# A change to a kernel

A Trainium2 kernel in Tile for eight cores. Each change is traced through the code before it is run; then its result is given, and at the end why.

## The inputs

From the reference program:

~~~python
kernel_name = 'mk_flamingo_gated_d1_seqx_r8_82ab09'
~~~

The reference program's inputs, by name, type and shape, before any split over the cores:

~~~text
x: bfloat16 [8, 128, 256]
ctx_2048: bfloat16 [8, 128, 256]
g_xattn: bfloat16 [1]
g_ffn: bfloat16 [1]
L0_xattn_Wq: bfloat16 [128, 128]
L0_xattn_bq: bfloat16 [128]
L0_xattn_Wk: bfloat16 [128, 128]
L0_xattn_bk: bfloat16 [128]
L0_xattn_Wv: bfloat16 [128, 128]
L0_xattn_bv: bfloat16 [128]
L0_xattn_Wo: bfloat16 [128, 128]
L0_xattn_bo: bfloat16 [128]
L0_ffn_w_router: bfloat16 [256, 32]
L0_ffn_corr_bias: bfloat16 [32]
L0_ffn_gate_w: bfloat16 [32, 256, 176]
L0_ffn_up_w: bfloat16 [32, 256, 176]
L0_ffn_down_w: bfloat16 [32, 176, 256]
L0_ffn_sh_gate_w: bfloat16 [256, 352]
L0_ffn_sh_up_w: bfloat16 [256, 352]
L0_ffn_sh_down_w: bfloat16 [352, 256]
~~~

## The kernel

This version passes the check below.

~~~python
import numpy as np
from concourse import bass, mybir
from concourse.libnrt import (
    PhysicalAddress,
    get_dma_mask_from_physical,
    logical_to_physical_core_id,
)
from concourse.masks import make_identity
BF = mybir.dt.bfloat16
F32 = mybir.dt.float32
F16 = mybir.dt.float16
I32 = mybir.dt.int32
ACT = mybir.ActivationFunctionType
ALU = mybir.AluOpType
AX = mybir.AxisListType
ET = mybir.EngineType
PE, POOL = ET.PE, ET.Pool
B, C, T = 8, 128, 256
NH, KC = 16, 8
SCALE = 1.0 / np.sqrt(KC)
E, M = 32, 176
NG, EG = 4, 8
NJ = EG * M // 128
EPS = 1e-5
def input_shard_spec():
    core = ("core_a", "core_b", "hbm")
    return {"x": (core, None, None), "ctx_2048": (core, None, None)}
def softmax_true_max(tc, nc, rot, psb, ident, hbf, q, kk, va, o_f):
    with tc.For_i(0, NH) as h:
        qm = rot.tile([128, T], F16, name="qm")
        nc.vector.tensor_scalar(
            out=qm[:], in0=q[:], scalar1=hbf[:, bass.ds(h, 1)], scalar2=None, op0=ALU.mult
        )
        for tt in range(2):
            f_ps = psb.tile([128, T], F32, name="f_ps", tag="b")
            nc.tensor.matmul(f_ps[:], qm[:, tt * 128 : (tt + 1) * 128], kk[:], start=True, stop=True)
            nm = rot.tile([128, 1], F32, name="nm")
            nc.vector.reduce_max(out=nm[:], in_=f_ps[:], axis=AX.X)
            nc.vector.tensor_scalar(out=nm[:], in0=nm[:], scalar1=-float(SCALE), scalar2=None, op0=ALU.mult)
            fp = rot.tile([128, T], BF, name="fp")
            nc.scalar.activation(fp[:], f_ps[:], ACT.Exp, scale=float(SCALE), bias=nm[:])
            ft_ps = psb.tile([128, 2, 128], BF, name="ft_ps", tag="b")
            ft = rot.tile([128, 2, 128], BF, name="ft")
            for s in range(2):
                nc.tensor.transpose(ft_ps[:, s, :], fp[:, s * 128 : (s + 1) * 128], ident[:])
            nc.vector.tensor_copy(out=ft[:], in_=ft_ps[:])
            vh = rot.tile([128, 2, KC + 1], F16, name="vh")
            nc.vector.tensor_copy(out=vh[:, :, None, :], in_=va[:, :, bass.ds(h, 1), :])
            po = psb.tile([128, KC + 1], F32, name="po", tag="b")
            for s in range(2):
                nc.tensor.matmul(po[:], ft[:, s, :], vh[:, s, :], start=(s == 0), stop=(s == 1))
            nc.vector.tensor_copy(out=o_f[:, tt, bass.ds(h, 1), :], in_=po[:, None, :])
def kernel(tc, ins, outs):
    nc = tc.nc
    out = outs[0]
    A = "L0_xattn_"
    F = "L0_ffn_"
    with (
        nc.allow_non_contiguous_dma("bias columns"),
        tc.sbuf_pool(name="const", bufs=1) as const,
        tc.sbuf_pool(name="wts", bufs=1) as wts,
        tc.sbuf_pool(name="work", bufs=1) as work,
        tc.sbuf_pool(name="rot", bufs=6) as rot,
        tc.psum_pool(name="psb", bufs=5) as psb,
        tc.psum_pool(name="psm", bufs=1) as psm,
        tc.psum_pool(name="psx", bufs=1) as psx,
        tc.manual_schedule(engines={ET.PE, ET.Activation, ET.DVE, ET.Pool, ET.SP}),
    ):
        x_sb = work.tile([128, T], BF, name="x_sb")
        c_sb = work.tile([128, T], BF, name="c_sb")
        w4 = work.tile([128, 4, 128], BF, name="w4")
        bcol = work.tile([128, 4], BF, name="bcol")
        bk_b = work.tile([128, 1], BF, name="bk_b")
        bq_b = work.tile([128, 1], BF, name="bq_b")
        nc.scalar.preload_act_table_set("natural_log_exp_and_others")
        gts = work.tile([128, 2], BF, name="gts")
        cb_b = work.tile([128, E], BF, name="cb_b")
        wr_b = work.tile([128, 2, E], BF, name="wr_b")
        shg = wts.tile([128, 2, 352], BF, name="shg")
        shu = wts.tile([128, 2, 352], BF, name="shu")
        shd = wts.tile([128, 3, 256], BF, name="shd")
        gs_, us_, gw, uw, dw = [], [], [], [], []
        for g in range(NG):
            gs_.append(wts.tile([128, EG, 2, M], BF, name=f"gs{g}"))
            us_.append(wts.tile([128, EG, 2, M], BF, name=f"us{g}"))
            gw.append(wts.tile([128, 2, EG, M], BF, name=f"gw{g}"))
            uw.append(wts.tile([128, 2, EG, M], BF, name=f"uw{g}"))
            dw.append(wts.tile([128, NJ, 256], BF, name=f"dw{g}"))
        def load_gu(stage, g, nm):
            es = slice(g * EG, (g + 1) * EG)
            nc.sync.dma_start(out=stage[g][:], in_=ins[F + nm][es].rearrange("e (p k) m -> p e k m", k=2))
        def load_d(g):
            es = slice(g * EG, (g + 1) * EG)
            nc.sync.dma_start(
                out=dw[g][:],
                in_=ins[F + "down_w"][es].rearrange("e m h -> (e m) h").rearrange("(p j) h -> p j h", j=NJ),
            )
        nc.sync.dma_start(out=x_sb[:], in_=ins["x"][0])
        nc.sync.dma_start(out=w4[:, 0, :], in_=ins[A + "Wk"][:, :])
        nc.sync.dma_start(out=w4[:, 1, :], in_=ins[A + "Wq"][:, :])
        nc.sync.dma_start(out=c_sb[:], in_=ins["ctx_2048"][0])
        nc.sync.dma_start(out=w4[:, 2, :], in_=ins[A + "Wv"][:, :])
        load_gu(gs_, 0, "gate_w")
        nc.sync.dma_start(out=w4[:, 3, :], in_=ins[A + "Wo"][:, :])
        nc.sync.dma_start(out=wr_b[:], in_=ins[F + "w_router"].rearrange("(k p) e -> p k e", k=2))
        nc.sync.dma_start(out=cb_b[:], in_=ins[F + "corr_bias"][None, :].to_broadcast((128, E)))
        nc.sync.dma_start(out=bcol[:, 2:3], in_=ins[A + "bv"][:, None])
        nc.sync.dma_start(out=bcol[:, 3:4], in_=ins[A + "bo"][:, None])
        load_gu(us_, 0, "up_w")
        nc.sync.dma_start(out=shg[:], in_=ins[F + "sh_gate_w"].rearrange("(p k) m -> p k m", k=2))
        nc.sync.dma_start(out=shu[:], in_=ins[F + "sh_up_w"].rearrange("(p k) m -> p k m", k=2))
        nc.sync.dma_start(
            out=shd[:, 0:2, :], in_=ins[F + "sh_down_w"][0:256].rearrange("(a p) h -> p a h", a=2)
        )
        nc.sync.dma_start(out=shd[:96, 2, :], in_=ins[F + "sh_down_w"][256:352])
        for g in range(1, NG):
            load_gu(gs_, g, "gate_w")
            load_gu(us_, g, "up_w")
            load_d(g - 1)
        load_d(NG - 1)
        nc.gpsimd.dma_start(out=bk_b[:], in_=ins[A + "bk"][:, None])
        ident = const.tile([128, 128], BF, name="ident")
        make_identity(nc, ident[:])
        nc.gpsimd.dma_start(out=bq_b[:], in_=ins[A + "bq"][:, None])
        nc.gpsimd.dma_start(out=gts[:, 0:1], in_=ins["g_xattn"][None, :].to_broadcast((128, 1)))
        nc.gpsimd.dma_start(out=gts[:, 1:2], in_=ins["g_ffn"][None, :].to_broadcast((128, 1)))
        every = work.tile([128, B, T], BF, name="every")
        nc.gpsimd.memset(every[:], 0.0)
        for g in range(NG):
            nc.gpsimd.tensor_copy(out=gw[g][:].rearrange("p k e m -> p e k m"), in_=gs_[g][:])
            nc.gpsimd.tensor_copy(out=uw[g][:].rearrange("p k e m -> p e k m"), in_=us_[g][:])
        eps_c = const.tile([128, 1], F32, name="eps_c")
        nc.vector.memset(eps_c[:], EPS)
        ones = const.tile([128, 128], BF, name="ones")
        nc.vector.memset(ones[:], 1.0)
        va = work.tile([128, 2, NH, KC + 1], F16, name="va")
        nc.vector.memset(va[:], 1.0)
        safe = work.tile([NH, 2], BF, name="safe")
        nc.vector.memset(safe[:], 1.0)
        def ln_scale(st, nm):
            mv = work.tile([128, 2], F32, name=nm + "mv")
            rs = work.tile([128, 1], F32, name=nm + "rs")
            nc.vector.bn_aggr(out=mv[:], in_=st)
            nc.scalar.activation(rs[:], mv[:, 1:2], ACT.Ln, bias=eps_c[:])
            nc.scalar.activation(rs[:], rs[:], ACT.Exp, scale=-0.5)
            return mv, rs
        mask1 = const.tile([128, 4], F32, name="mask1")
        nc.vector.reduce_sum(
            out=mask1[:], in_=ident[:].rearrange("p (i j r) -> p j i r", i=4, j=4, r=8), axis=AX.XY
        )
        st1 = work.tile([128, 6], F32, name="st1")
        nc.vector.bn_stats(out=st1[:], in_=x_sb[:])
        mv1, rs1 = ln_scale(st1[:], "l1")
        mask = const.tile([128, 4, 128], F16, name="mask")
        nc.vector.tensor_copy(out=mask[:], in_=mask1[:, :, None].to_broadcast((128, 4, 128)))
        wT = work.tile([128, 4, 128], BF, name="wT")
        def w_transpose(i, pool, tag):
            w_ps = pool.tile([128, 128], BF, name="w_ps", tag=tag)
            nc.tensor.transpose(w_ps[:], w4[:, i, :], ident[:])
            nc.vector.tensor_copy(out=wT[:, i, :], in_=w_ps[:])
        H2 = [slice(0, 128), slice(128, 256)]
        w_transpose(0, psb, "b")
        bkq = work.tile([128, 2], F32, name="bkq")
        nc.vector.tensor_copy(out=bkq[:, 0:1], in_=bk_b[:])
        wq_ps = psb.tile([128, 128], BF, name="wq_ps", tag="b")
        nc.tensor.transpose(wq_ps[:], w4[:, 1, :], ident[:])
        nc.scalar.copy(out=wT[:, 1, :], in_=wq_ps[:])
        xn = work.tile([128, T], F16, name="xn")
        kk = work.tile([128, T], F16, name="kk")
        q = work.tile([128, T], F16, name="q")
        km = work.tile([128, 4, T], F16, name="km")
        k_ps = [psb.tile([128, 128], F32, name=f"k_ps{s}", tag="b") for s in range(2)]
        q_ps = [psb.tile([128, 128], F32, name=f"q_ps{s}", tag="b") for s in range(2)]
        for s in range(2):
            nc.tensor.matmul(k_ps[s][:], wT[:, 0, :], c_sb[:, H2[s]], start=True, stop=True)
        for s in range(2):
            nc.vector.tensor_scalar(
                out=xn[:, H2[s]], in0=x_sb[:, H2[s]], scalar1=mv1[:, 0:1], scalar2=rs1[:],
                op0=ALU.subtract, op1=ALU.mult,
            )
            if s == 0:
                nc.vector.tensor_copy(out=bkq[:, 1:2], in_=bq_b[:])
            nc.tensor.matmul(q_ps[s][:], wT[:, 1, :], xn[:, H2[s]], start=True, stop=True)
        for s in range(2):
            nc.scalar.activation(kk[:, H2[s]], k_ps[s][:], ACT.Identity, bias=bkq[:, 0:1])
            nc.scalar.activation(q[:, H2[s]], q_ps[s][:], ACT.Identity, bias=bkq[:, 1:2])
            nc.vector.tensor_tensor(
                out=km[:, :, H2[s]], in0=mask[:], in1=kk[:, None, H2[s]].to_broadcast((128, 4, 128)), op=ALU.mult
            )
        pT = work.tile([128, 2, 2, NH, 128], BF, name="pT")
        def qk(sc, tt, s, i, j):
            nc.tensor.matmul(
                sc[:, j, :], km[32 * i : 32 * i + 32, j, H2[s]], q[32 * i : 32 * i + 32, H2[tt]],
                start=True, stop=True,
            )
        def expo(sc, tt, s, i, j0=0, j1=4):
            nc.scalar.activation(
                pT[:, tt, s, 4 * i + j0 : 4 * i + j1, :], sc[:, j0:j1, :], ACT.Exp, scale=float(SCALE)
            )
        def scores(tt, s, i):
            sc = psb.tile([128, 4, 128], F32, name="sc", tag="b")
            for j in range(4):
                qk(sc, tt, s, i, j)
            expo(sc, tt, s, i)
        def pv(o_ps, tt, i):
            for h in range(4 * i, 4 * i + 4):
                for s in range(2):
                    nc.tensor.matmul(
                        o_ps[:, h, :], pT[:, tt, s, h, :], va[:, s, h, :], start=(s == 0), stop=(s == 1)
                    )
        for j0 in (0, 2):
            sc = psb.tile([128, 4, 128], F32, name="sc", tag="b")
            for j in (j0, j0 + 1):
                qk(sc, 0, 0, 0, j)
            expo(sc, 0, 0, 0, j0, j0 + 2)
        for i in range(1, 4):
            scores(0, 0, i)
        hb = const.tile([128, NH], BF, name="hb")
        nc.vector.reduce_max(out=hb[:], in_=ident[:].rearrange("p (h r) -> p h r", r=KC), axis=AX.X)
        hbf = const.tile([128, NH], F32, name="hbf")
        nc.vector.tensor_copy(out=hbf[:], in_=hb[:])
        identh = const.tile([128, 128], F16, name="identh")
        nc.vector.tensor_copy(out=identh[:], in_=ident[:])
        sq = work.tile([128, 2, T], BF, name="sq")
        nc.vector.tensor_tensor(out=sq[:, 0, :], in0=q[:], in1=q[:], op=ALU.mult)
        w_transpose(2, psb, "b")
        nc.vector.tensor_tensor(out=sq[:, 1, :], in0=kk[:], in1=kk[:], op=ALU.mult)
        scores(0, 1, 0)
        v_ps = psm.tile([128, 2, 128], F32, name="v_ps", tag="m")
        for s in range(2):
            nc.tensor.matmul(v_ps[:, s, :], c_sb[:, H2[s]], wT[:, 2, :], start=True, stop=True)
        for s in range(2):
            nc.vector.tensor_copy(out=va[:, s, :, 0:KC], in_=v_ps[:, s, :].rearrange("p (h k) -> p h k", h=NH))
        tg = const.tile([128, 2], F32, name="tg")
        for i in range(1, 4):
            scores(0, 1, i)
        nc.scalar.activation(tg[:], gts[:], ACT.Exp, scale=2.0)
        w_transpose(3, psb, "b")
        scores(1, 0, 0)
        x2_ps = [psx.tile([128, 128], F32, name="x2_ps0", tag="x0"), None]
        o_ps0 = psx.tile([128, NH, KC + 1], F32, name="o_ps0", tag="x1")
        st2 = work.tile([128, 2, 6], F32, name="st2")
        oT = [work.tile([128, 128], F16, name=f"oT{tt}") for tt in range(2)]
        o_sbs = [work.tile([128, NH, KC], F16, name=f"o_sb{tt}") for tt in range(2)]
        def residual(tt):
            nc.tensor.matmul(x2_ps[tt][:], ident[:], x_sb[:, H2[tt]], start=True, stop=False)
        def normalize(tt, o, pool, tag):
            rec = work.tile([128, NH], F32, name="rec")
            nc.vector.reciprocal(out=rec[:], in_=o[:, :, KC])
            o_sb = o_sbs[tt]
            nc.vector.scalar_tensor_tensor(
                out=o_sb[:], in0=o[:, :, 0:KC], scalar=tg[:, 0:1],
                in1=rec[:, :, None].to_broadcast((128, NH, KC)), op0=ALU.mult, op1=ALU.mult,
            )
            if tt == 1:
                bn2(0)
            oT_ps = pool.tile([128, 128], F16, name="oT_ps", tag=tag)
            nc.tensor.transpose(oT_ps[:], o_sb[:].rearrange("p h k -> p (h k)"), identh[:])
            nc.vector.tensor_copy(out=oT[tt][:], in_=oT_ps[:])
        def project(tt):
            nc.tensor.matmul(x2_ps[tt][:], wT[:, 3, :], oT[tt][:], start=False, stop=True)
        def bn2(tt):
            nc.vector.bn_stats(out=st2[:, tt, :], in_=x2_ps[tt][:])
        n_ps = psm.tile([NH, 2, T], F32, name="n_ps", tag="m")
        nc.tensor.matmul(n_ps[:], hb[:], sq[:], start=True, stop=True)
        nmax = work.tile([NH, 2], F32, name="nmax")
        nc.vector.reduce_max(out=nmax[:], in_=n_ps[:], axis=AX.X)
        nc.vector.tensor_scalar(
            out=safe[:, 0:1], in0=nmax[:, 0:1], scalar1=nmax[:, 1:2], scalar2=float((60.0 / SCALE) ** 2),
            op0=ALU.mult, op1=ALU.is_le,
        )
        scores(1, 0, 1)
        scores(1, 0, 2)
        nc.vector.tensor_scalar(out=tg[:], in0=tg[:], scalar1=1.0, scalar2=None, op0=ALU.add)
        nc.vector.reciprocal(out=tg[:], in_=tg[:])
        nc.vector.tensor_scalar(out=tg[:], in0=tg[:], scalar1=-2.0, scalar2=1.0, op0=ALU.mult, op1=ALU.add)
        for i in range(2):
            pv(o_ps0, 0, i)
        scores(1, 0, 3)
        scores(1, 1, 0)
        c_ps = psm.tile([1, 1], F32, name="c_ps", tag="m")
        nc.tensor.matmul(c_ps[:], safe[:, 0:1], safe[:, 1:2], start=True, stop=True)
        safe_i = work.tile([1, 1], I32, name="safe_i")
        nc.vector.tensor_copy(out=safe_i[:], in_=c_ps[:])
        scores(1, 1, 1)
        scores(1, 1, 2)
        for i in range(2, 4):
            pv(o_ps0, 0, i)
        scores(1, 1, 3)
        residual(0)
        o_ps1 = psm.tile([128, NH, KC + 1], F32, name="o_ps1", tag="m")
        pv(o_ps1, 1, 0)
        normalize(0, o_ps0[:], psb, "b")
        pv(o_ps1, 1, 1)
        cnt = nc.values_load(safe_i[0:1, 0:1], min_val=0, max_val=16)
        for i in range(2, 4):
            pv(o_ps1, 1, i)
        with tc.If(cnt < 16, preferred_fallthrough_block=False):
            o_f = work.tile([128, 2, NH, KC + 1], F32, name="o_f")
            softmax_true_max(tc, nc, rot, psb, ident, hbf, q, kk, va, o_f)
            nc.vector.tensor_copy(out=o_ps1[:], in_=o_f[:, 1])
            normalize(0, o_f[:, 0], psb, "b")
        project(0)
        x2_ps[1] = psx.tile([128, 128], F32, name="x2_ps1", tag="x1")
        residual(1)
        xr_ps = psb.tile([128, 2, 128], BF, name="xr_ps", tag="b")
        for tt in range(2):
            nc.tensor.transpose(xr_ps[:, tt, :], x_sb[:, H2[tt]], ident[:])
        xr = work.tile([128, 2, 128], BF, name="xr")
        nc.scalar.copy(out=xr[:], in_=xr_ps[:])
        cs_ps = psb.tile([128, E], F32, name="cs_ps", tag="b")
        for tt in range(2):
            nc.tensor.matmul(cs_ps[:], ones[:], wr_b[:, tt, :], start=(tt == 0), stop=(tt == 1))
        cs = work.tile([128, E], F32, name="cs")
        nc.scalar.copy(out=cs[:], in_=cs_ps[:])
        normalize(1, o_ps1[:], psb, "b")
        ow_ps = psb.tile([128, E], F32, name="ow_ps", tag="b")
        for tt in range(2):
            nc.tensor.matmul(
                ow_ps[:], o_sbs[tt][:].rearrange("p h k -> p (h k)"), wr_b[:, tt, :],
                start=(tt == 0), stop=(tt == 1),
            )
        ow = work.tile([128, E], F16, name="ow")
        nc.scalar.copy(out=ow[:], in_=ow_ps[:])
        project(1)
        bn2(1)
        def keep_busy(n, width):
            for _ in range(n):
                nc.tensor.matmul(
                    busy[:, :width], gw[0][:, 0].rearrange("p e m -> p (e m)")[:, 0:128],
                    gs_[0][:].rearrange("p e k m -> p (e k m)")[:, 0:width], start=True, stop=True,
                )
        busy = psb.tile([128, 512], F32, name="busy", tag="b")
        keep_busy(1, 512)
        lg_ps = psm.tile([128, E + 1], F32, name="lg_ps", tag="m")
        for tt in range(2):
            nc.tensor.matmul(lg_ps[:, 0:E], xr[:, tt, :], wr_b[:, tt, :], start=(tt == 0), stop=False)
        nc.tensor.matmul(lg_ps[:, 0:E], wT[:, 3, :], ow[:], start=False, stop=True)
        nc.tensor.matmul(lg_ps[:, E : E + 1], wT[:, 3, :], bcol[:, 2:3], start=True, stop=True)
        keep_busy(2, 512)
        keep_busy(1, 256)
        mv2, rs2 = ln_scale(st2[:], "l2")
        warm = work.tile([128, 1], F32, name="warm")
        nc.scalar.activation(warm[:], rs2[:], ACT.Silu)
        x2c = work.tile([128, T], F16, name="x2c")
        for tt in range(2):
            nc.vector.tensor_scalar(
                out=x2c[:, H2[tt]], in0=x2_ps[tt][:], scalar1=mv2[:, 0:1], scalar2=None, op0=ALU.subtract
            )
        diag = work.tile([128, 128], F16, name="diag")
        nc.vector.tensor_scalar(out=diag[:], in0=identh[:], scalar1=rs2[:], scalar2=None, op0=ALU.mult)
        nlg = work.tile([128, E], F32, name="nlg")
        nc.vector.scalar_tensor_tensor(
            out=nlg[:], in0=cs[:], scalar=mv2[:, 0:1], in1=lg_ps[:, 0:E], op0=ALU.mult, op1=ALU.subtract
        )
        nrs = work.tile([128, 1], F32, name="nrs")
        nc.vector.tensor_scalar(out=nrs[:], in0=rs2[:], scalar1=-0.5, scalar2=None, op0=ALU.mult)
        th = work.tile([128, E], F32, name="th")
        nc.scalar.activation(th[:], nlg[:], ACT.Tanh, scale=nrs[:])
        boe = work.tile([128, 1], F32, name="boe")
        nc.vector.tensor_scalar(out=boe[:], in0=lg_ps[:, E : E + 1], scalar1=bcol[:, 3:4], scalar2=None, op0=ALU.add)
        boe2 = work.tile([128, 1], F32, name="boe2")
        nc.vector.tensor_tensor(out=boe2[:], in0=boe[:], in1=tg[:, 0:1], op=ALU.mult)
        htg = const.tile([128, 1], F32, name="htg")
        nc.vector.tensor_scalar(out=htg[:], in0=tg[:, 1:2], scalar1=0.5, scalar2=None, op0=ALU.mult)
        cbp = work.tile([128, E], F32, name="cbp")
        nc.vector.tensor_scalar(out=cbp[:], in0=cb_b[:], scalar1=0.5, scalar2=None, op0=ALU.add)
        xT_ps = [psb.tile([128, 128], F32, name=f"xT_ps{k}", tag="b") for k in range(2)]
        xT = work.tile([128, 2, 128], F16, name="xT")
        for k in range(2):
            nc.tensor.matmul(
                xT_ps[k][:], x2c[:].rearrange("p (h k) -> p k h", k=2)[:, k, :], diag[:], start=True, stop=True
            )
        y_ps = [psx.tile([128, 128], F32, name=f"y_ps{tt}", tag=f"x{tt}") for tt in range(2)]
        for tt in range(2):
            nc.tensor.matmul(y_ps[tt][:], ident[:], x_sb[:, H2[tt]], start=True, stop=False)
            nc.tensor.matmul(y_ps[tt][:], wT[:, 3, :], oT[tt][:], start=False, stop=False)
        for k in range(2):
            nc.vector.tensor_copy(out=xT[:, k, :], in_=xT_ps[k][:])
        n_down = [0]
        total = 3 + NG * NJ
        def spans(n, widths):
            out_, a = [], 0
            while a < n:
                b = a
                while b < n and widths[b] == widths[a]:
                    b += 1
                out_.append((widths[a], slice(a, b)))
                a = b
            return out_
        def gu(js, widths, lhs_g, lhs_u, cbg=None, evac=False, scale=1.0):
            n = len(js)
            g_ps = psb.tile([128, 4, 128], F32, name="g_ps", tag="b")
            u_ps = psb.tile([128, 4, 128], F32, name="u_ps", tag="b")
            for ps_, lhs in ((g_ps, lhs_g), (u_ps, lhs_u)):
                for a, j in enumerate(js):
                    for k in range(2):
                        nc.tensor.matmul(
                            ps_[: widths[a], a, :], lhs(k, j), xT[:, k, :], start=(k == 0), stop=(k == 1)
                        )
            sg = rot.tile([128, 4, 128], BF, name="sg")
            hh = rot.tile([128, 4, 128], BF, name="hh")
            for w, sl in spans(n, widths):
                nc.scalar.activation(sg[:w, sl], g_ps[:w, sl], ACT.Silu)
            u = u_ps
            if evac:
                u = rot.tile([128, 4, 128], BF, name="u_sb")
                for w, sl in spans(n, widths):
                    nc.scalar.activation(
                        u[:w, sl], u_ps[:w, sl], ACT.Copy, scale=scale if isinstance(scale, float) else scale[:w]
                    )
            if cbg is not None:
                sc_ = rot.tile([128, 4, 128], BF, name="sc_")
                nc.vector.tensor_tensor(
                    out=sc_[:, :n], in0=sg[:, :n], in1=cbg[:, None, :].to_broadcast((128, n, 128)), op=ALU.mult
                )
                sg = sc_
            def mul():
                for w, sl in spans(n, widths):
                    nc.vector.tensor_tensor(out=hh[:w, sl], in0=u[:w, sl], in1=sg[:w, sl], op=ALU.mult)
                return hh
            return mul
        def comb_mul(hh, n, g):
            h2 = rot.tile([128, 4, 128], BF, name="h2")
            nc.vector.tensor_tensor(
                out=h2[:, :n], in0=hh[:, :n], in1=cb[:, g, None, :].to_broadcast((128, n, 128)), op=ALU.mult
            )
            return h2
        def down(hh, js, widths, rhs):
            n = len(js)
            n_down[0] += n
            last = n_down[0] == total
            order = [(a, tt) for a in range(n) for tt in range(2)]
            if last:
                order.sort(key=lambda at: at[1])
            for a, tt in order:
                nc.tensor.matmul(
                    y_ps[tt][:], hh[: widths[a], a, :], rhs(js[a])[:, H2[tt]], start=False,
                    stop=last and a == n - 1,
                )
        W4 = [128] * 4
        batches = [(g, js) for g in range(NG) for js in (range(0, 4), range(4, 8), range(8, 11))]
        def routed_gu(b, cbg=None, evac=False):
            g, js = batches[b]
            return gu(
                js, W4,
                lambda k, j: gw[g][:, k].rearrange("p e (q j) -> p j (e q)", j=NJ)[:, j],
                lambda k, j: uw[g][:, k].rearrange("p e (q j) -> p j (e q)", j=NJ)[:, j],
                cbg, evac,
            )
        def routed_down(b, h2):
            g, js = batches[b]
            down(h2, js, W4, lambda j: dw[g][:, j, :])
        sh_w = [128, 128, 96]
        sh_mul = gu(
            range(3), sh_w,
            lambda k, j: shg[:, k, j * 128 : j * 128 + sh_w[j]],
            lambda k, j: shu[:, k, j * 128 : j * 128 + sh_w[j]],
            evac=True, scale=tg[:, 1:2],
        )
        sfc = work.tile([128, E], F32, name="sfc")
        nc.vector.scalar_tensor_tensor(out=sfc[:], in0=th[:], scalar=0.5, in1=cbp[:], op0=ALU.mult, op1=ALU.add)
        sig = work.tile([128, E], F32, name="sig")
        nc.vector.tensor_scalar(out=sig[:], in0=th[:], scalar1=htg[:], scalar2=htg[:], op0=ALU.mult, op1=ALU.add)
        f = sfc[:].rearrange("p (g e) -> p g e", e=4)
        ps = work.tile([128, 8, 6], F32, name="ps")
        nc.vector.tensor_tensor(out=ps[:, :, 0:3], in0=f[:, :, 0:3], in1=f[:, :, 1:4], op=ALU.add)
        nc.vector.tensor_tensor(out=ps[:, :, 3:5], in0=f[:, :, 0:2], in1=f[:, :, 2:4], op=ALU.add)
        nc.vector.tensor_tensor(out=ps[:, :, 5:6], in0=f[:, :, 0:1], in1=f[:, :, 3:4], op=ALU.add)
        gs = work.tile([128, 8], F32, name="gs")
        nc.vector.reduce_max(out=gs[:], in_=ps[:], axis=AX.X)
        muls = [routed_gu(b, evac=True) for b in range(2)]
        g8 = work.tile([128, 8], F32, name="g8")
        nc.vector.max(out=g8[:], in_=gs[:])
        pen = work.tile([128, 8], F32, name="pen")
        nc.vector.tensor_scalar(
            out=pen[:], in0=gs[:], scalar1=g8[:, 3:4], scalar2=-1e30, op0=ALU.is_lt, op1=ALU.mult
        )
        mk = work.tile([128, E], F32, name="mk")
        nc.vector.tensor_tensor(
            out=mk[:].rearrange("p (g e) -> p g e", e=4), in0=f, in1=pen[:, :, None].to_broadcast((128, 8, 4)),
            op=ALU.add,
        )
        m8 = work.tile([128, 8], F32, name="m8")
        nc.vector.max(out=m8[:], in_=mk[:])
        comb = work.tile([128, E, 16], BF, name="comb")
        cb_ps = psm.tile([128, NG, 128], BF, name="cb_ps", tag="m")
        cb = work.tile([128, NG, 128], BF, name="cb")
        def expand(e0, e1):
            n = e1 - e0
            nc.vector.scalar_tensor_tensor(
                out=comb[:, e0:e1, :],
                in0=mk[:, e0:e1, None].to_broadcast((128, n, 16)),
                scalar=m8[:, 5:6],
                in1=sig[:, e0:e1, None].to_broadcast((128, n, 16)),
                op0=ALU.is_ge,
                op1=ALU.mult,
            )
        def expand_t(g0, g1):
            for g in range(g0, g1):
                nc.tensor.transpose(
                    cb_ps[:, g, :], comb[:].rearrange("p e r -> p (e r)")[:, g * 128 : (g + 1) * 128], ident[:]
                )
        expand(0, EG)
        expand_t(0, 1)
        expand(EG, E)
        sh_h = sh_mul()
        nc.vector.tensor_copy(out=cb[:, 0, :], in_=cb_ps[:, 0, :])
        muls.append(routed_gu(2, evac=True))
        expand_t(1, NG)
        down(sh_h, range(3), sh_w, lambda j: shd[: sh_w[j], j, :])
        h2s = [comb_mul(muls[b](), len(batches[b][1]), 0) for b in range(2)]
        nc.vector.tensor_copy(out=cb[:, 1:, :], in_=cb_ps[:, 1:, :])
        h2s.append(comb_mul(muls[2](), len(batches[2][1]), 0))
        LAG = 3
        nb = len(batches)
        done = 0
        for b in range(3, nb):
            h2s.append(routed_gu(b, cb[:, batches[b][0], :])())
            while done <= b - LAG:
                routed_down(done, h2s[done])
                done += 1
        while done < nb:
            routed_down(done, h2s[done])
            done += 1
        y = work.tile([128, T], BF, name="y")
        nc.vector.tensor_scalar(out=y[:, H2[0]], in0=y_ps[0][:], scalar1=boe2[:], scalar2=None, op0=ALU.add)
        nc.scalar.activation(y[:, H2[1]], y_ps[1][:], ACT.Identity, bias=boe2[:])
        with tc.collective(replica_groups=[list(range(8))], shared_outs=[every[:]], sems=1) as cc:
            (recv,) = cc.sems
            for arm in tc.SwitchCoreId([POOL], n=256):
                rank = arm.logical % 8
                lg0 = arm.logical - rank
                par = arm.node_id_4 & 1
                src = arm.pa.phys
                dst = logical_to_physical_core_id(lg0, par, trn_type="TRN2")
                pa = PhysicalAddress.from_phys(dst, node_id=arm.node_id_4)
                if rank:
                    cc.remote_dma(
                        every[:, rank, :], y[:], remote_sem=recv, pid=pa.pnc, routing_id=pa.rid,
                        dma_engine_mask=get_dma_mask_from_physical(src, dst),
                    )
                else:
                    inc = sum(
                        bin(
                            get_dma_mask_from_physical(
                                logical_to_physical_core_id(lg0 + r, par, trn_type="TRN2"), dst
                            )
                        ).count("1")
                        for r in range(1, 8)
                    )
                    cc.wait_entry_barrier(synchronizes=[every[:]])
                    cc.wait_inc(recv, inc, acquire=[every[:]])
        nc.scalar.dma_start(out=out[0], in_=y[:])
        nc.sync.dma_start(out=out[1:8].rearrange("b c t -> c b t"), in_=every[:, 1:8, :])
~~~

## The check

Each version is built for the chip and then run in the instruction-level simulator with its race detector on. The run must end, and the outputs must be finite and agree with the reference within bounds. A version can fail by a data race, a semaphore race, a deadlock, NaN or inf, wrong values, a read of memory that it has not written, or a refusal by the build. The simulator fills memory that was never written with NaN and refuses most reads of bytes that still belong to an earlier tile. Tile gives a tile its slot at its first write; tiles of one tag take their slots in the order in which the code first writes them, while other ready work may be reordered; a deadlock over slots is found when the kernel is built. The race detector takes semaphore waits and drains, with what follows from them, as order. Queue order serves between TensorE's matmuls and transposes, except in the row-tile case below; on another engine it does not order a compute instruction's write after an earlier compute instruction's read, whatever the distance. It also counts as data races, when nothing orders them, two engines on one PSUM bank and 32-partition quadrant, reads included; two matmuls from different row tiles of one tiling mode into one bank and quadrant; and two Pool instructions in which different Q7 cores both read or both write the same 16 partitions, the cores being counted from each operand's start partition. A wait on an engine's compute instruction covers its earlier compute instructions. Most reads of SBUF or PSUM bytes last written under another tensor's name are refused, padding included.

## Change 1, to the kernel above

~~~diff
--- before.py
+++ after.py
@@ -314,6 +314,10 @@
         cs = work.tile([128, E], F32, name="cs")
         nc.scalar.copy(out=cs[:], in_=cs_ps[:])
         normalize(1, o_ps1[:], psb, "b")
+        htg = const.tile([128, 1], F32, name="htg")
+        nc.vector.tensor_scalar(out=htg[:], in0=tg[:, 1:2], scalar1=0.5, scalar2=None, op0=ALU.mult)
+        cbp = work.tile([128, E], F32, name="cbp")
+        nc.vector.tensor_scalar(out=cbp[:], in0=cb_b[:], scalar1=0.5, scalar2=None, op0=ALU.add)
         ow_ps = psb.tile([128, E], F32, name="ow_ps", tag="b")
         for tt in range(2):
             nc.tensor.matmul(
@@ -340,8 +344,7 @@
         keep_busy(2, 512)
         keep_busy(1, 256)
         mv2, rs2 = ln_scale(st2[:], "l2")
-        warm = work.tile([128, 1], F32, name="warm")
-        nc.scalar.activation(warm[:], rs2[:], ACT.Silu)
+        nc.scalar.preload_act_table_set("silu_and_others")
         x2c = work.tile([128, T], F16, name="x2c")
         for tt in range(2):
             nc.vector.tensor_scalar(
@@ -357,14 +360,6 @@
         nc.vector.tensor_scalar(out=nrs[:], in0=rs2[:], scalar1=-0.5, scalar2=None, op0=ALU.mult)
         th = work.tile([128, E], F32, name="th")
         nc.scalar.activation(th[:], nlg[:], ACT.Tanh, scale=nrs[:])
-        boe = work.tile([128, 1], F32, name="boe")
-        nc.vector.tensor_scalar(out=boe[:], in0=lg_ps[:, E : E + 1], scalar1=bcol[:, 3:4], scalar2=None, op0=ALU.add)
-        boe2 = work.tile([128, 1], F32, name="boe2")
-        nc.vector.tensor_tensor(out=boe2[:], in0=boe[:], in1=tg[:, 0:1], op=ALU.mult)
-        htg = const.tile([128, 1], F32, name="htg")
-        nc.vector.tensor_scalar(out=htg[:], in0=tg[:, 1:2], scalar1=0.5, scalar2=None, op0=ALU.mult)
-        cbp = work.tile([128, E], F32, name="cbp")
-        nc.vector.tensor_scalar(out=cbp[:], in0=cb_b[:], scalar1=0.5, scalar2=None, op0=ALU.add)
         xT_ps = [psb.tile([128, 128], F32, name=f"xT_ps{k}", tag="b") for k in range(2)]
         xT = work.tile([128, 2, 128], F16, name="xT")
         for k in range(2):
@@ -377,6 +372,10 @@
             nc.tensor.matmul(y_ps[tt][:], wT[:, 3, :], oT[tt][:], start=False, stop=False)
         for k in range(2):
             nc.vector.tensor_copy(out=xT[:, k, :], in_=xT_ps[k][:])
+        boe = work.tile([128, 1], F32, name="boe")
+        nc.vector.tensor_scalar(out=boe[:], in0=lg_ps[:, E : E + 1], scalar1=bcol[:, 3:4], scalar2=None, op0=ALU.add)
+        boe2 = work.tile([128, 1], F32, name="boe2")
+        nc.vector.tensor_tensor(out=boe2[:], in0=boe[:], in1=tg[:, 0:1], op=ALU.mult)
         n_down = [0]
         total = 3 + NG * NJ
         def spans(n, widths):
~~~

### Trace

1. The diff, hunk by hunk.
- Hunk 1: `htg` (const, [128,1] F32) and `cbp` (work, [128,32] F32) move up to just after `normalize(1, ...)`, before the `ow_ps` matmuls; both run on Vector.
- Hunk 2: `warm` and its Silu activation go; `nc.scalar.preload_act_table_set("silu_and_others")` takes their place after `ln_scale(st2[:], "l2")`.
- Hunk 3: `boe`, `boe2`, `htg` and `cbp` leave their place after `th`.
- Hunk 4: `boe` and `boe2` return after the two `xT` copies and after the first `y_ps` matmuls. `boe` reads `lg_ps[:, E:E+1]`, tag "m" of `psm` (bufs=1).

2. Are the inputs of `htg` written at the new place? It reads `tg[:, 1:2]`. `tg` is written by the Exp of `gts`, then by three Vector instructions ending in `scalar1=-2.0, scalar2=1.0`, all before `pv(o_ps0, 0, i)`. No later line writes `tg`; `normalize` only reads it. The value is final, so `htg` = 0.5*tanh(g_ffn) as before.

3. `cbp` reads `cb_b[:]`, filled by the sync DMA `ins[F + "corr_bias"]`, the ninth on that queue. Tile puts the wait on the reader. Could an earlier Vector wait on that DMA close a cycle? The queue holds only input loads into bufs=1 tiles with names of their own, so no load waits on compute. Closes.

4. Operand legality: `htg` is SBUF to SBUF with immediates; `cbp` takes BF in and F32 out, start partition 0 everywhere. Consumers are `sfc` (`in1=cbp[:]`) and `sig` (`scalar1=htg[:]`), both much later in the shared-expert section. The names still bind before use, and no other line rebinds either.

5. Does the Vector order at the new spot make a cycle? Before it: the `oT[1]` copy out of `oT_ps`. After it: `bn2(1)`, which needs `project(1)`, which needs `oT[1]`. `htg` and `cbp` wait only on a DMA and earlier Vector work, and PE's `ow_ps` matmuls and `project(1)` do not read them. No cycle.

6. Hunk 4 and the slot of tag "m": the order of first writes in `psm` is v_ps, n_ps, c_ps, o_ps1, lg_ps, cb_ps. `cb_ps` is first written by `expand_t(0, 1)`, after `expand(0, EG)`. The last read of `lg_ps` is now `boe`, issued after the `xT` copies. Does `boe` still precede that write? `boe` stands before `gu` for the shared expert, hence before `expand_t`. The release waits on Vector's `boe`, and the transpose already needs `comb`, a later Vector instruction. No cycle.

7. Does `boe` now wait on something that waits on the release of `lg_ps`? It follows `xT[:, k, :]` copies on Vector, which wait on the `xT_ps` matmuls, which wait on `x2c` and `diag`. On PE, between those matmuls and anything further come the `y_ps` matmuls.
`y_ps[0]` takes tag "x0" after `x2_ps0`, and `y_ps[1]` takes "x1" after `x2_ps1`; their last reads are `x2c` on Vector, earlier than the copies. `boe` is not needed by any of these. Closes.

8. PSUM bank conflict: `boe` reads the `lg_ps` bank on Vector. `nlg` reads it earlier on the same engine, and PE's last write there is the `lg_ps[:, E : E + 1]` matmul. Its `start=True` clears bits, not data, so columns 0 to 31 stand. `y_ps` lies in other pools, so no bank is shared.

9. `boe`'s operands: in0 in PSUM, `bcol[:, 3:4]` a BF pointer scalar, as written before. `boe2` is read only in the final `y` instructions, `scalar1=boe2[:]` and `bias=boe2[:]`. Both bindings still exist before that.

10. The removed `warm`: does anything read it? The only mentions are the two removed lines. Its Silu served to bring in a table; `th` is a Tanh and later calls are Silu, Copy and Identity. Does correctness hang on the preload? The Trainium skill's ScalarE page states that a missing function yields wrong numbers but that a compiler pass puts a load before every activation that needs one. A badly placed preload therefore costs time.

11. The preload has no data operand. Can it be placed ahead of the Ln/Exp of `ln_scale`? `tc.manual_schedule` lists `ET.Activation`, so it stays in written order after the `rs2` Exp; even a shift would be covered by inserted loads. Is the name "silu_and_others" legal? The kernel already uses `preload_act_table_set("natural_log_exp_and_others")` at its head; the skill's set table is partial and lists no silu set, so the name cannot be confirmed from print. `gelu_and_others` and `sigmoid_and_others` show the pattern. Whether Tanh sits in that set decides only a reload.

12. Does the preload wait on `rs2`, and did `warm` carry a needed wait? `th` reads `nlg` and `nrs`, both from Vector, and `nrs` reads `rs2`; their waits are their own. `diag` waits on the Exp itself. Nothing depended on `warm`.

13. Weighing: no fault found. The riskiest access is the later read of `lg_ps` by `boe`, closed by `expand_t(0, 1)` depending on `comb`, which Vector writes after `boe`. The residual doubt is the unconfirmed set name. The forecast is a pass.

Verdict before the run: it passes the check (chance of passing: 90 in 100).

### Result

The version passed the check.

## Why change 1 passed

A near version deadlocked:

~~~text
concourse.bass_interp.DeadlockException: Deadlock detected!
Tile cb_ps_686 (needed by I-689, InstMatmult from kernel.py::496) is waiting for a slot of tag 'm' of pool 'psm' (bufs=1); all of that tag's slots are held by lg_ps_562.
If the tiles on a line above must be live at the same time, raise bufs= for their tag or give some of them another tag.
Core 0, ins I-693, InstTensorCopy from kernel.py::503 deadlocked waiting for instruction I-689, InstMatmult from kernel.py::496 to complete in instruction I-693
Core 0, ins I-696, InstMatmult from kernel.py::393 deadlocked waiting for instruction I-689, InstMatmult from kernel.py::496 to start in instruction I-696
[cut]
~~~

From that version to this one:

~~~diff
--- before.py
+++ after.py
@@ -373,4 +373,8 @@
         for k in range(2):
             nc.vector.tensor_copy(out=xT[:, k, :], in_=xT_ps[k][:])
+        boe = work.tile([128, 1], F32, name="boe")
+        nc.vector.tensor_scalar(out=boe[:], in0=lg_ps[:, E : E + 1], scalar1=bcol[:, 3:4], scalar2=None, op0=ALU.add)
+        boe2 = work.tile([128, 1], F32, name="boe2")
+        nc.vector.tensor_tensor(out=boe2[:], in0=boe[:], in1=tg[:, 0:1], op=ALU.mult)
         n_down = [0]
         total = 3 + NG * NJ
@@ -508,8 +512,4 @@
         nc.vector.tensor_copy(out=cb[:, 1:, :], in_=cb_ps[:, 1:, :])
         h2s.append(comb_mul(muls[2](), len(batches[2][1]), 0))
-        boe = work.tile([128, 1], F32, name="boe")
-        nc.vector.tensor_scalar(out=boe[:], in0=lg_ps[:, E : E + 1], scalar1=bcol[:, 3:4], scalar2=None, op0=ALU.add)
-        boe2 = work.tile([128, 1], F32, name="boe2")
-        nc.vector.tensor_tensor(out=boe2[:], in0=boe[:], in1=tg[:, 0:1], op=ALU.mult)
         LAG = 3
         nb = len(batches)
~~~

The place that could break is the single slot of tag "m" in `psm` (bufs=1). `lg_ps` holds it until its last read, and `boe`, reading `lg_ps[:, E : E + 1]`, is that read. The next tile of the tag is `cb_ps`, first written by the transpose in `expand_t(0, 1)`.

In this version `boe` stands right after the `xT` copies, ahead of `expand(0, EG)` and `expand_t(0, 1)`. It needs only `lg_ps`, `bcol` and earlier Vector work, so the slot is freed before any Vector instruction needs `cb_ps`.

In the near version `boe` stood after `nc.vector.tensor_copy(out=cb[:, 1:, :], in_=cb_ps[:, 1:, :])`. Under `tc.manual_schedule` Vector keeps its written order, so `boe` came behind copies that read `cb_ps`, while the write of `cb_ps` waited for `boe` to release `lg_ps`. The message names this: `cb_ps_686`, needed by I-689, waits for a slot "held by lg_ps_562", and the copy I-693 waits for I-689. I-693 is the first copy, of `cb_ps[:, 0, :]`: the message puts it at line 503, five lines above the `cb[:, 1:, :]` copy that heads the second hunk at line 508.

The message shows the slot still held by `lg_ps`. The deciding rule is that Tile's release of a tile depends on all of the tile's accessors, so a slot passes on only after the old tile's last access.

The trace in hindsight. The forecast was right. Step 6 decided it: `boe` "stands before `gu` for the shared expert, hence before `expand_t`", with `comb` a later Vector product. Steps 2, 4, 5 and 9 hold against the code. Step 3 is false in "The queue holds only input loads": the last `nc.sync.dma_start` stores `out[1:8]` and reads `every`, which the collective fills. That store is written after every load, so the conclusion of step 3 stands.

Step 7 holds: none of the `y_ps` writes it speaks of needs `boe`. Step 8 holds too: `y_ps` lies in `psx` and `lg_ps` in `psm`.

Step 11 left the name "silu_and_others" unconfirmed, a guess from a pattern; the pass settles that the build accepts it. Which functions the set holds, and any reload on a chip, are not run.

To carry over. When a PSUM read moves in a manually scheduled kernel, find the next tile of the same single-slot tag and check that the read still precedes, on its own engine, every instruction that waits for that tile's first write.
